# A change to a kernel

A Trainium2 kernel in raw Bass. Each change is traced through the code before it is run; then its result is given, and at the end why.

## The inputs

The reference program's inputs, by name, type and shape:

~~~text
x: float32 [2, 512, 128]
ctx_1024: float32 [2, 77, 128]
L0_xattn_in_proj_w: float32 [384, 128]
L0_xattn_in_proj_b: float32 [384]
L0_xattn_out_w: float32 [128, 128]
L0_xattn_out_b: float32 [128]
L0_xattn_score_w: float32 [1, 128]
L0_xattn_score_b: float32 [1]
L1_xattn_WQ1: float32 [128, 128]
L1_xattn_WK1: float32 [128, 128]
L1_xattn_WV1: float32 [128, 128]
L1_xattn_WQ2: float32 [128, 128]
L1_xattn_WK2: float32 [128, 128]
L1_xattn_WV2: float32 [128, 128]
L1_xattn_W_ff1: float32 [128, 512]
L1_xattn_b_ff1: float32 [512]
L1_xattn_W_ff2: float32 [512, 128]
L1_xattn_b_ff2: float32 [128]
L1_xattn_g1: float32 [128]
L1_xattn_be1: float32 [128]
L1_xattn_g2: float32 [128]
L1_xattn_be2: float32 [128]
L1_xattn_g3: float32 [128]
L1_xattn_be3: float32 [128]
L2_xattn_ln1_g: float32 [128]
L2_xattn_ln1_b: float32 [128]
L2_xattn_sa_wq: float32 [128, 128]
L2_xattn_sa_bq: float32 [128]
L2_xattn_sa_wk: float32 [128, 128]
L2_xattn_sa_bk: float32 [128]
L2_xattn_sa_wv: float32 [128, 128]
L2_xattn_sa_bv: float32 [128]
L2_xattn_sa_wo: float32 [128, 128]
L2_xattn_sa_bo: float32 [128]
L2_xattn_ln2_g: float32 [128]
L2_xattn_ln2_b: float32 [128]
L2_xattn_ca_wq: float32 [128, 128]
L2_xattn_ca_bq: float32 [128]
L2_xattn_ca_wk: float32 [128, 128]
L2_xattn_ca_bk: float32 [128]
L2_xattn_ca_wv: float32 [128, 128]
L2_xattn_ca_bv: float32 [128]
L2_xattn_ca_wo: float32 [128, 128]
L2_xattn_ca_bo: float32 [128]
L2_xattn_ln3_g: float32 [128]
L2_xattn_ln3_b: float32 [128]
L2_xattn_fc1_w: float32 [128, 512]
L2_xattn_fc1_b: float32 [512]
L2_xattn_fc2_w: float32 [512, 128]
L2_xattn_fc2_b: float32 [128]
L3_xattn_ln1_g: float32 [128]
L3_xattn_ln1_b: float32 [128]
L3_xattn_ln2_g: float32 [128]
L3_xattn_ln2_b: float32 [128]
L3_xattn_ln3_g: float32 [128]
L3_xattn_ln3_b: float32 [128]
L3_xattn_a1_wq: float32 [128, 128]
L3_xattn_a1_wk: float32 [128, 128]
L3_xattn_a1_wv: float32 [128, 128]
L3_xattn_a1_wo: float32 [128, 128]
L3_xattn_a1_bo: float32 [128]
L3_xattn_a2_wq: float32 [128, 128]
L3_xattn_a2_wk: float32 [128, 128]
L3_xattn_a2_wv: float32 [128, 128]
L3_xattn_a2_wo: float32 [128, 128]
L3_xattn_a2_bo: float32 [128]
L3_xattn_ff_w1: float32 [128, 1024]
L3_xattn_ff_b1: float32 [1024]
L3_xattn_ff_w2: float32 [512, 128]
L3_xattn_ff_b2: float32 [128]
L3_xattn_d_q1: float32 [1]
L3_xattn_d_k1: float32 [1]
L3_xattn_d_v1: float32 [1]
L3_xattn_d_w1: float32 [1]
L3_xattn_d_q2: float32 [1]
L3_xattn_d_k2: float32 [1]
L3_xattn_d_v2: float32 [1]
L3_xattn_d_w2: float32 [1]
~~~

## The kernel

This version passes the check below. Parts that the changes do not touch are left out, as marked.

~~~python
from contextlib import ExitStack
import numpy as np
import concourse.bass as bass
from concourse import mybir
F32 = mybir.dt.float32
BF16 = mybir.dt.bfloat16
ALU = mybir.AluOpType
ACT = mybir.ActivationFunctionType
AX = mybir.AxisListType.X
P = 128
D = 128
B, N, M = 2, 512, 77
H = 16
DH = D // H
QB = N // P
T = B * QB
NT = B * N
U = B * H
TOPK = 10
FF = 512
FC = FF // P
EPS = 1e-5
MASKED = -1e30
# ... lines 24 to 28 left out
ONE_SCALE = float(np.float32(1.0) / np.sqrt(np.float32(D)))
# ... lines 30 to 39 left out
ROWS = ["L0_bv", "L0_xattn_out_b", "L1_xattn_b_ff2", "L2_xattn_sa_bv", "L2_xattn_sa_bo", "L2_xattn_ca_bv",
# ... lines 41 to 45 left out
SQUARE = ["L1_xattn_WK2", "L1_xattn_WV2", "L2_xattn_ca_wk", "L2_xattn_ca_wv", "L3_xattn_a2_wk", "L3_xattn_a2_wv",
          "L1_xattn_WQ1", "L1_xattn_WK1", "L1_xattn_WV1", "L1_xattn_WQ2",
          "L2_xattn_sa_wq", "L2_xattn_sa_wk", "L2_xattn_sa_wv", "L2_xattn_sa_wo",
          "L2_xattn_ca_wq", "L2_xattn_ca_wo",
# ... lines 50 to 60 stand in the diff
STOP = 3
def rope_tables():
# ... lines 63 to 65 left out
    return np.stack([np.tile(np.concatenate([c, c]), (H, 1)), np.tile(np.concatenate([-s, s]), (H, 1))])
def build(nc, ins, out, stop=99):
    ctx = ExitStack()
    with ctx:
        def sb(name, shape, dt=F32):
            return ctx.enter_context(nc.sbuf_tensor(name, shape, dt))
# ... lines 72 to 78 stand in the diff
            "norm": (["L2.ln1", "L2.ln2", "L2.ln3", "L3.ln1", "L3.ln2", "L3.ln3"], dict(xh=B)),
        }
# ... lines 81 to 85 left out
        def count(stage, signal):
            return shared.get(f"{stage}.{signal}", ("", 0))[1]
        def S(name):
            name = shared.get(name, (name, 0))[0]
            if name not in sems:
# ... lines 91 to 97 stand in the diff
        cols = sb("cols", [P, NCOL])
        rows = sb("rows", [1, len(ROWS), D])
# ... lines 100 to 105 left out
        W = {n: wsq[:, i, :] for i, n in enumerate(SQUARE)}
        l1_w1, l1_w2 = sb("l1_w1", [P, FF]), sb("l1_w2", [P, FC, D])
        l2_w1, l2_w2 = sb("l2_w1", [P, FF]), sb("l2_w2", [P, FC, D])
        l3_w1, l3_w2 = sb("l3_w1", [P, 2 * FF]), sb("l3_w2", [P, FC, D])
        cos_t, sin_t = sb("cos_t", [P, N]), sb("sin_t", [P, N])
# ... lines 111 to 117 stand in the diff
        minus_half = sb("minus_half", [P, QB])
        c255 = sb("c255", [P, P], BF16)
# ... lines 120 to 122 left out
        e_buf = sb("e_buf", [P, 2, 2048])
        t_buf = sb("t_buf", [P, 2, 2048], BF16)
        pt_buf = sb("pt_buf", [P, 2, 512])
        xT = sb("xT", [P, NT])
        xh = sb("xh", [P, T, D])
        ctxT = sb("ctxT", [P, B * M])
        qT, kT = sb("qT", [P, NT]), sb("kT", [P, NT])
        ta, tb = sb("ta", [P, NT]), sb("tb", [P, NT])
# ... lines 131 to 133 left out
        st = sb("st", [P, T, 6])
        mv = sb("mv", [P, T, 2])
        rstd = sb("rstd", [P, T])
# ... lines 137 to 143 stand in the diff
        k_stack = sb("k_stack", [P, U * N], BF16)
# ... lines 145 to 151 stand in the diff
        l0_best = sb("l0_best", [B, 8])
        l0_next = sb("l0_next", [B, 8])
# ... lines 154 to 160 left out
        l0_st = sb("l0_st", [80, 3, 4])
        l0_pt = e_buf[0:M, 1, 1024:1024 + B * H * TOPK]
# ... lines 163 to 177 stand in the diff
            return a[:, i * P:(i + 1) * P]
        def col(name, k=0):
# ... lines 180 to 182 left out
        def sc(k):
            return scalars[:, k:k + 1]
        def half(a, i):
            return a[:, i * N:(i + 1) * N]
        def half_rows(a, i):
            return a[:, i * QB:(i + 1) * QB, :]
# ... lines 189 to 193 left out
        for layer in ("L1", "L2", "L3"):
# ... lines 195 to 203 left out
        def _(sp):
# ... lines 205 to 216 left out
            sp.dma_start(cos_t[:, :], rope_dram[0]).then_inc(S("rope.loaded"), 16)
            sp.dma_start(sin_t[:, :], rope_dram[1]).then_inc(S("rope.loaded"), 16)
            sp.dma_start(spread[:, :, :].rearrange("p n d -> p (n d)"), ins["spread"].broadcast_to([P, len(SPREAD) * D])
                         ).then_inc(S("spread.loaded"), 16)
            for w1, w2, n1, n2 in ((l1_w1, l1_w2, "L1_xattn_W_ff1", "L1_xattn_W_ff2"),
                                   (l2_w1, l2_w2, "L2_xattn_fc1_w", "L2_xattn_fc2_w"),
# ... lines 223 to 244 stand in the diff
            sp.wait_ge(S("out.stored"), 16 * B)
        @block.gpsimd
        def _(pool):
            def select(m, pattern, base, mult, fill, op, src=None):
                return pool.affine_select(out=m, in_=m if src is None else src, compare_op=op, fill=fill, base=base,
                                          pattern=pattern, channel_multiplier=mult)
# ... lines 251 to 257 stand in the diff
            pool.memset(c255[:, :], QMAX).then_inc(S("const.base"), 1)
# ... lines 259 to 289 stand in the diff
            def rstds(name):
                for k in range(B):
                    r = rstd[:, k * QB:(k + 1) * QB]
                    pool.wait_ge(S("ln.mv"), B * ln_index[name] + k + 1)
                    pool.tensor_scalar(r, mv[:, k * QB:(k + 1) * QB, 1], EPS, None, ALU.add).then_inc(S("ln.ve"), 1)
                    pool.wait_ge(S("ln.ve"), B * ln_index[name] + k + 1)
                    pool.tensor_tensor(r, r, minus_half[:, :], ALU.pow).then_inc(S("ln.rstd"), 1)
            def post_norm(name, g, be):
                for k in range(B):
                    pool.wait_ge(S(f"{name}.scaled"), count(name, "scaled") + k + 1)
# ... lines 300 to 302 left out
            pool.wait_ge(S("spread.loaded"), 16)
            for k in range(3):
# ... lines 305 to 314 stand in the diff
                            pool.tensor_tensor(tick[:, p:p + 1], minus_half[:, 0:1], minus_half[:, 0:1], ALU.mult
                                               ).then_inc(S("L3.tick"), 1)
# ... lines 317 to 324 left out
        def _(pe):
# ... lines 326 to 345 left out
                def scores(i):
                    if i >= 2:
                        pe.wait_ge(S("one.exp"), count(name, "exp") + i - 1)
                    n = width(i)
                    mm = pe.matmul(ps[:, 2 + i % 2, 0:n], tile(qT, i), keys(i), start=True, stop=not causal)
                    if causal:
                        mm = pe.matmul(ps[:, 2 + i % 2, n - P:n], ident16[:, :], hide_q[:, :], start=False, stop=True)
                    mm.then_inc(S("one.s"), 1)
                def turn(i):
                    pe.wait_ge(S("one.exp"), count(name, "exp") + i + 1)
                    if i >= 2:
                        pe.wait_ge(S("one.pt"), count(name, "pt") + i - 1)
                    n = width(i)
                    for c in range(0, n, P):
                        w = min(P, n - c)
                        mm = pe.transpose(ps[0:w, 4 + i % 2, c:c + P], e_buf[:, i % 2, c:c + w], ident[:, :])
                    mm.then_inc(S("one.t"), 1)
                def outputs(i):
                    pe.wait_ge(S("one.pt"), count(name, "pt") + i + 1)
                    if i >= 2:
                        pe.wait_ge(S("one.x"), count(name, "x") + i - 1)
                    n = width(i)
                    for c in range(0, n, P):
                        w = min(P, n - c)
                        mm = pe.matmul(ps[:, 6 + i % 2, 0:P], pt_buf[0:w, i % 2, c:c + P], values(i, c // P),
                                       start=(c == 0), stop=(c + P >= n))
                    mm.then_inc(S("one.o"), 1)
# ... lines 373 to 405 left out
            def out_project(name, wo, bo, rows_ready, each=1):
                turn_state(name, xh, rows_ready, each)
                for k in range(B):
                    pe.wait_ge(S("state.T"), state(name, k))
                    for t in range(QB):
                        o = ps[:, 2 + k, t * P:(t + 1) * P]
# ... lines 412 to 417 stand in the diff
                        pe.wait_ge(S("cross.sub"), count(name, "sub") + i)
                    q = tile(q_int if v_dtype == BF16 else qT, i)
                    for g, (h0, n) in enumerate(CROSS_GROUPS):
                        mm = pe.matmul(ps[:, g, 0:n * M], q, keys[:, i // QB, h0:h0 + n, :], start=True, stop=True)
                    mm.then_inc(S("cross.s"), 1)
                def turn(i, c):
                    n = 4 * i + c
                    pe.wait_ge(S("cross.p"), count(name, "p") + i + 1)
                    if n >= 2:
                        pe.wait_ge(S("cross.pt"), count(name, "pt") + n - 1)
                    for j in range(4):
                        h = 4 * c + j
                        mm = pe.transpose(ps[0:M, 3 + c % 2, j * P:(j + 1) * P],
                                          e_buf[:, i % 2, h * M:(h + 1) * M], ident[:, :])
                    mm.then_inc(S("cross.t"), 1)
                def outputs(i, c):
                    n = 4 * i + c
                    pe.wait_ge(S("cross.pt"), count(name, "pt") + n + 1)
                    if c == 0 and i >= 2:
                        pe.wait_ge(S("cross.rows"), count(name, "rows") + i - 1)
                    src = t_buf if v_dtype == BF16 else pt_buf
                    for j in range(4):
                        h = 4 * c + j
                        mm = pe.matmul(ps[:, 6 + i % 2, h * DH:(h + 1) * DH], src[0:M, c % 2, j * P:(j + 1) * P],
                                       values(i // QB)[:, h * DH:(h + 1) * DH], start=True, stop=True)
                    mm.then_inc(S("cross.o"), 1)
                pe.wait_ge(S("cross.q"), count(name, "q") + B)
                for i in range(T + 1):
                    if i < T:
                        scores(i)
                    if i >= 1:
                        for c in range(5):
                            if c < 4:
# ... lines 451 to 457 stand in the diff
                    mm = pe.transpose(ps[:, k, t * P:(t + 1) * P], x[:, k * QB + t, :], ident[:, :])
                mm.then_inc(S("L0.turned"), 1)
            pe.wait_ge(S("cols.loaded"), 16)
            pe.transpose(ps[:, 2, 0:NCOL], col_rows[:, :], ident[0:NCOL, 0:NCOL]).then_inc(S("cols.turned"), 1)
# ... lines 462 to 558 left out
            if stop >= 2:
                turn_state("L2.sa", xh, "L2.ln1.xh")
                qkv("L2.sa", W["L2_xattn_sa_wq"], W["L2_xattn_sa_wk"], W["L2_xattn_sa_wv"], "L2_xattn_sa_bv")
                for n, src in enumerate((qT, kT)):
                    for k in range(B):
# ... lines 564 to 624 stand in the diff
                    project("L2.ca", W["L2_xattn_ca_wq"], k, 2 + k).then_inc(S("L2.ca.q.mm"), 1)
                for k in range(B):
# ... lines 627 to 635 stand in the diff
                turn_state("L3.sa", xh, "L3.ln1.xh")
# ... lines 637 to 697 left out
        def _(act):
            def copy(o, i, sem):
                act.activation(o, i, ACT.Copy).then_inc(S(sem), 1)
# ... lines 701 to 715 left out
            def single_attention(name, width):
                for i in range(T + 1):
                    if i < T:
# ... lines 719 to 721 left out
                        act.activation(e_buf[:, i % 2, 0:width(i)], ps[:, 2 + i % 2, 0:width(i)], ACT.Exp,
                                       bias=stats[:, 1, i:i + 1], scale=ONE_SCALE, accum_out=stats[:, 2, i:i + 1]
# ... lines 724 to 731 left out
            def hidden(name, func, bias):
                for n in range(B * FC):
                    k, c = divmod(n, FC)
# ... lines 735 to 740 stand in the diff
                        act.wait_ge(S("cross.mul"), i)
                        e = e_buf[:, (i - 1) % 2, 0:H * M]
                        act.activation(e, e, ACT.Identity, bias=magic_col[:, :]).then_inc(S("cross.p"), 1)
                    if i < T:
                        act.wait_ge(S("cross.sub"), count(name, "sub") + i + 1)
# ... lines 746 to 788 left out
            if stop >= 2:
# ... lines 790 to 815 stand in the diff
            if stop >= 3:
# ... lines 817 to 862 left out
        def _(dve):
            own = [0]
            def then(ins):
                own[0] += 1
                ins.then_inc(S("dve.own"), 1)
                dve.wait_ge(S("dve.own"), own[0])
# ... lines 869 to 910 left out
            def rotate(dst, raw, swapped, scale, sem, cos=cos_t, sin=sin_t):
                a, b = half_of(dst, ta), half_of(dst, tb)
                dve.scalar_tensor_tensor(a, raw, scale, cos[:, :], ALU.mult, ALU.mult)
                then(dve.scalar_tensor_tensor(b, swapped, scale, sin[:, :], ALU.mult, ALU.mult))
                dve.tensor_tensor(half(dst[0], dst[1]), a, b, ALU.add).then_inc(S(sem), 1)
            def half_of(dst, buf):
                return half(buf, dst[1])
            def quantise(dst, src, tmp, recip_step):
# ... lines 919 to 924 stand in the diff
                    e = e_buf[:, p, 0:H * M].rearrange("p (h m) -> p h m", m=M)
                    dve.wait_ge(S("cross.exp" if quantised else "cross.p"), i + 1)
# ... lines 927 to 933 left out
                def start(i):
# ... lines 935 to 942 left out
                    for g, (h0, n) in enumerate(CROSS_GROUPS):
                        s = ps[:, g, 0:n * M].rearrange("p (h m) -> p h m", m=M)
                        e = e_buf[:, p, h0 * M:(h0 + n) * M].rearrange("p (h m) -> p h m", m=M)
                        ins = dve.tensor_tensor(e, s, cr_max[:, p, h0:h0 + n].unsqueeze(2).broadcast_to([P, n, M]),
                                                ALU.subtract)
                    ins.then_inc(S("cross.sub"), 1)
                for i in range(T + 1):
# ... lines 950 to 953 left out
                    if i >= 1:
# ... lines 955 to 967 left out
                        else:
                            ins = dve.tensor_tensor(xh[:, j, :].rearrange("p (h d) -> p h d", d=DH),
                                                    o.rearrange("p (h d) -> p h d", d=DH),
# ... lines 971 to 976 stand in the diff
            dve.wait_ge(S("cols.turned"), 3)
            dve.tensor_copy(cols[:, :], ps[:, 2, 0:NCOL]).then_inc(S("cols.made"), 1)
            then(dve.tensor_copy(scalars[:, :], ps[:, 2, 64:73]))
            dve.tensor_copy(ctxT[:, :], ps[:, 2, 128:128 + B * M]).then_inc(S("ctxT.made"), 1)
            dve.wait_ge(S("cols.made"), 1)
            dve.tensor_copy(z3[:, 1:2], col("L0_xattn_score_w")).then_inc(S("L0.z3"), 1)
            dve.reciprocal(sders[:, 0:8], scalars[:, 0:8])
            for k in range(2):
                dve.scalar_tensor_tensor(sders[:, 8 + k:9 + k], sc(4 * k), HEAD_SCALE, sc(4 * k + 1),
                                         ALU.mult, ALU.mult)
                ins = dve.tensor_tensor(sders[:, 10 + k:11 + k], sc(4 * k + 2), sc(4 * k + 3), ALU.mult)
# ... lines 988 to 994 left out
            then(dve.match_replace(l0_sc, l0_next[:, :], l0_left, TAKEN))
# ... lines 996 to 1005 stand in the diff
                ins = dve.tensor_tensor(onehot[:, b, :, :], r.unsqueeze(2).broadcast_to([P, QB, TOPK]),
# ... lines 1007 to 1017 left out
            for b in range(B):
                ins = dve.tensor_tensor(
# ... lines 1020 to 1065 left out
            if stop >= 1:
# ... lines 1067 to 1075 left out
                dve.wait_ge(S("L1.ln2.x"), count("L1.ln2", "x") + B)
                add_to_x("L1.ff", 4)
                norm("L1.ln3", "L1.ff.x", 1, to=4)
            if stop >= 2:
# ... lines 1080 to 1137 stand in the diff
            if stop >= 3:
                norm("L3.ln1", "L2.ff.x", 1)
                for k in range(B):
                    dve.wait_ge(S("L3.sa.q.mm"), k + 1)
# ... lines 1142 to 1223 left out
    rows = [a["L0_xattn_in_proj_b"][2 * P:3 * P]] + [a[name] for name in ROWS[1:]]
# ... lines 1225 to 1232 left out
    arrays, ins = {}, {}
    for name, value in given.items():
        arrays[f"in_{name}"] = value
        ins[name] = nc.dram_tensor(f"in_{name}", value.shape, mybir.dt.from_np(value.dtype),
                                   kind="ExternalInput").ap()
# ... lines 1238 to 1241 left out
~~~

## The check

Each version is built for the chip and then run in the instruction-level simulator with its race detector on. The run must end, and the outputs must be finite and agree with the reference within bounds. A version can fail by a data race, a semaphore race, a deadlock, NaN or inf, wrong values, a read of memory that it has not written, or a refusal by the build. The simulator fills memory that was never written with NaN and refuses most reads of bytes that still belong to an earlier tile.

## Change 1, to the kernel above

~~~diff
--- before.py
+++ after.py
@@ -50,11 +50,12 @@
           "L3_xattn_a1_wq", "L3_xattn_a1_wk", "L3_xattn_a1_wv", "L3_xattn_a1_wo",
           "L3_xattn_a2_wq", "L3_xattn_a2_wo"]
 SQUARE_LOAD = 6
-TERMS = [(0, 0), (0, 1), (1, 0), (1, 1), (0, 2), (2, 0), (1, 2), (2, 1)]
-SHIFT_ROW = len(TERMS) * DH
-STACK = SHIFT_ROW + 2
-KEY_TILE_AT = {0: 0, 1: 512, 3: 896, 2: 1024}
-CAUSAL_COLS = 1280
+BANDS = 4
+V = H // BANDS
+BAND = P // BANDS
+VW = DH + 1
+def spare_row(v):
+    return BAND - 1 - DH * v
 HIDDEN = (2, 3, 6, 7)
 DEEP = 4
 CROSS_GROUPS = [(0, 6), (6, 6), (12, 4)]
@@ -72,7 +73,9 @@
         sems = {}
         families = {
             "one": (["L1.sa", "L1.ca"], dict(s=T, exp=T, t=T, pt=T, o=T, m=T, x=T)),
-            "cross": (["L2.ca", "L3.ca"], dict(s=T, sub=T, p=T, t=4 * T, pt=4 * T, o=4 * T, rows=T, q=B)),
+            "heads": (["L2.sa", "L2.ca"], dict(qk=4 * T, max=4 * T, maxT=B * V, qs=B * V, s=8 * T, e=8 * T,
+                                               pv=4 * T, o=B * V, ot=B * V, out=B * V)),
+            "cross": (["L3.ca"], dict(s=T, sub=T, p=T, t=4 * T, pt=4 * T, o=4 * T, rows=T, q=B)),
             "ff": (["L1.ff", "L2.ff", "L3.ff"], dict(h=B * FC, hid=B * FC)),
             "add": (["L1.ff", "L2.ca0", "L2.co", "L2.ff", "L3.ca0", "L3.co", "L3.ff"], dict(o=B, x=B)),
             "postnorm": (["L1.ln1", "L1.ln2", "L1.ln3"], dict(scaled=B, x=B)),
@@ -91,7 +94,6 @@
                 sems[name] = ctx.enter_context(nc.semaphore(name.replace(".", "_")))
             return sems[name]
         rope_dram = nc.inline_tensor(rope_tables(), name="rope_tables").ap()
-        parts_dram = nc.dram_tensor("parts_dram", (2, 3, D, NT), BF16, kind="Internal").ap()
         x = sb("x", [P, T, D])
         ctx_rows = sb("ctx_rows", [M, B, D])
         col_rows = sb("col_rows", [NCOL, P])
@@ -111,7 +113,8 @@
         ident, ident16 = sb("ident", [P, P]), sb("ident16", [P, P], BF16)
         swap = sb("swap", [P, P])
         hide_q = sb("hide_q", [P, P], BF16)
-        hide_k = sb("hide_k", [P, P], BF16)
+        band_mask = sb("band_mask", [P, V])
+        band_one = sb("band_one", [P, V])
         head_mask = sb("head_mask", [P, H])
         ones_row = sb("ones_row", [1, P])
         ranks = sb("ranks", [P, TOPK])
@@ -137,7 +140,9 @@
         kc = sb("kc", [P, 4, B * M])
         vc = sb("vc", [M, 4, B, D])
         vc3 = sb("vc3", [M, B, D], BF16)
-        km2 = sb("km2", [P, B, H, M])
+        km2 = sb("km2", [P, B, V, M])
+        k12 = sb("k12", [P, B, V, M])
+        vc2 = sb("vc2", [M, B, H, VW])
         km3 = sb("km3", [P, B, H, M], BF16)
         stats = sb("stats", [P, 8, 16])
         q_stack = sb("q_stack", [P, U * N], BF16)
@@ -145,7 +150,7 @@
         v_neg = q_stack[:, 3 * NT:4 * NT].rearrange("p (t b d) -> p t b d", b=B, d=D)
         cv = sb("cv", [P, B, D])
         sders = sb("sders", [P, 16])
-        row_recip = sb("row_recip", [P, QB, H])
+        row_recip = sb("row_recip", [P, 2, QB, BANDS])
         cr_max, cr_sum, cr_rec = (sb(n, [P, 2, H]) for n in ("cr_max", "cr_sum", "cr_rec"))
         z3 = sb("z3", [P, 3])
         l0_sc, l0_left, l0_zero, tokrank = (e_buf[0:B, 0, k * N:(k + 1) * N] for k in range(4))
@@ -163,15 +168,18 @@
         l0_od = e_buf[:, 1, 1536:1536 + B * H * TOPK].rearrange("p (b h q) -> p b h q", b=B, h=H)
         l0_ot = sb("l0_ot", [P, B, TOPK])
         l0_ao = sb("l0_ao", [TOPK, B, D])
-        parts = e_buf[:, :, :].rearrange("p a n -> p (a n)")[:, 0:3 * NT].bitcast(BF16).rearrange(
-            "p (s k n) -> p s k n", s=2, k=3)
         q_int, k_int = q_stack[:, 0:NT], q_stack[:, NT:2 * NT]
         v_int = q_stack[:, 2 * NT:3 * NT].rearrange("p (t b d) -> p t b d", b=B, d=D)
         e_units = [e_buf[:, 0, :], e_buf[:, 1, :], q_stack[:, 4 * NT:4 * NT + 4096].bitcast(F32),
                    q_stack[:, 4 * NT + 4096:4 * NT + 8192].bitcast(F32)]
-        v_one = sb("v_one", [P, QB, U, DH + 1])
-        neg_max = sb("neg_max", [P, U * QB])
-        shift = sb("shift", [P, 2, P], BF16)
+        km = q_stack[:, 0:8 * NT].bitcast(F32).rearrange("p (v n) -> p v n", v=V)
+        k1 = q_stack[:, 8 * NT:16 * NT].bitcast(F32).rearrange("p (v n) -> p v n", v=V)
+        q_shift = k_stack[:, 0:8 * NT].bitcast(F32).rearrange("p (b v n) -> p b v n", b=B, v=V)
+        neg_max = k_stack[:, 8 * NT:16 * NT].bitcast(F32)
+        v_one = sb("v_one", [P, QB, B, H, VW])
+        e_ring = [e_buf[:, i // 2, i % 2 * NT:(i % 2 + 1) * NT].rearrange("p (j n) -> p j n", j=2) for i in range(4)]
+        e_ring += [t_buf[:, i, :].bitcast(F32).rearrange("p (j n) -> p j n", j=2) for i in range(2)]
+        o_sb = sb("o_sb", [P, 2, N])
         ps = ctx.enter_context(nc.psum_tensor("ps", [P, 8, 512], F32))
         ps_flat = ps[:, :, :].rearrange("p b c -> p (b c)")
         def tile(a, i):
@@ -223,22 +231,6 @@
                                    (l3_w1, l3_w2, "L3_xattn_ff_w1", "L3_xattn_ff_w2")):
                 sp.dma_start(w1[:, :], ins[n1]).then_inc(S("ffw.loaded"), 16)
                 sp.dma_start(w2[:, :, :], ins[n2].rearrange("(c p) d -> p c d", p=P)).then_inc(S("ffw.loaded"), 16)
-            if stop >= 2:
-                for side, (name, stack) in enumerate((("q", q_stack), ("k", k_stack))):
-                    for part in range(3):
-                        sp.wait_ge(S(f"L2.{name}.parts"), part + 1)
-                        sp.dma_start(parts_dram[side, part], parts[:, side, part, :]).then_inc(S(f"L2.{name}.stored"), 16)
-                    sp.wait_ge(S(f"L2.{name}.stored"), 48)
-                    for s, term in enumerate(TERMS):
-                        for b in range(B):
-                            dst = stack[s * DH:(s + 1) * DH, b * H * N:(b + 1) * H * N]
-                            src = parts_dram[side, term[side], :, b * N:(b + 1) * N]
-                            sp.dma_start(dst.rearrange("d (h n) -> d h n", h=H),
-                                         src.rearrange("(h d) n -> d h n", d=DH)).then_inc(S("L2.stacked"), 16)
-                sp.wait_ge(S("L2.shift"), 2)
-                for r in range(2):
-                    sp.dma_start(q_stack[SHIFT_ROW + r:SHIFT_ROW + r + 1, :].rearrange("o (r c) -> o r c", c=P),
-                                 shift[:, r, :]).then_inc(S("L2.shift.placed"), 16)
             for k in range(B):
                 sp.wait_ge(S(final), count(*final.rsplit(".", 1)) + final_each * (k + 1))
                 sp.dma_start(half_rows(out_dram, k), half_rows(x, k)).then_inc(S("out.stored"), 16)
@@ -251,7 +243,6 @@
             pool.memset(ident[:, :], 0.0).then_inc(S("const.base"), 1)
             pool.memset(ident16[:, :], 0.0).then_inc(S("const.base"), 1)
             pool.memset(hide_q[:, :], 0.0).then_inc(S("const.base"), 1)
-            pool.memset(hide_k[:, :], 0.0).then_inc(S("const.base"), 1)
             pool.memset(head_mask[:, :], 1.0).then_inc(S("const.base"), 1)
             pool.memset(ones_row[:, :], 1.0).then_inc(S("const.base"), 1)
             pool.memset(minus_half[:, :], -0.5).then_inc(S("const.base"), 1)
@@ -259,31 +250,32 @@
             pool.memset(relu_top[:, :], MAGIC + QMAX).then_inc(S("const.base"), 1)
             for r in range(TOPK):
                 pool.memset(ranks[:, r:r + 1], float(r + 1)).then_inc(S("const.base"), 1)
-            pool.wait_ge(S("const.base"), 9 + TOPK)
+            pool.wait_ge(S("const.base"), 8 + TOPK)
             select(ident[:, :], [[-1, P]], 0, 1, 1.0, ALU.not_equal).then_inc(S("const.made"), 1)
             select(ident16[:, :], [[-1, P]], 0, 1, 1.0, ALU.not_equal).then_inc(S("const.made"), 1)
             select(hide_q[:, :], [[-1, P]], 0, 1, MASKED, ALU.is_ge).then_inc(S("const.made"), 1)
-            select(hide_k[:, :], [[1, P]], 0, -1, MASKED, ALU.is_ge).then_inc(S("const.made"), 1)
             select(head_mask[:, :], [[-DH, H]], 0, 1, 0.0, ALU.is_ge).then_inc(S("const.made"), 1)
-            pool.wait_ge(S("const.made"), 5)
+            pool.wait_ge(S("const.made"), 4)
             select(head_mask[:, :], [[DH, H]], DH - 1, -1, 0.0, ALU.is_ge).then_inc(S("const.made"), 1)
             sw, idn = (a[:, :].rearrange("p (h s d) -> p h s d", s=2, d=DH // 2) for a in (swap, ident))
             pool.tensor_copy(sw[:, :, 0, :], idn[:, :, 1, :]).then_inc(S("const.made"), 1)
             pool.tensor_copy(sw[:, :, 1, :], idn[:, :, 0, :]).then_inc(S("const.made"), 1)
-            pool.memset(v_one[:, :, :, DH:DH + 1], 1.0).then_inc(S("stack.ones"), 1)
-            pool.wait_ge(S("stack.ones"), 1)
-            pool.memset(q_stack[SHIFT_ROW:STACK, :].bitcast(F32), 0.0).then_inc(S("stack.ones"), 1)
-            pool.wait_ge(S("stack.ones"), 2)
-            pool.memset(k_stack[SHIFT_ROW:STACK, :], 1.0).then_inc(S("stack.ones"), 1)
+            pool.memset(neg_max[:, :], 0.0).then_inc(S("heads.base"), 1)
+            pool.memset(vc2[:, :, :, DH:DH + 1], 1.0).then_inc(S("heads.base"), 1)
+            pool.memset(v_one[:, :, :, :, DH:DH + 1], 1.0).then_inc(S("heads.base"), 1)
             def masked_keys(dst, src, b):
                 pool.tensor_tensor(dst[:, b, :, :], src[:, b * M:(b + 1) * M].unsqueeze(1).broadcast_to([P, H, M]),
                                    head_mask[:, :].unsqueeze(2).broadcast_to([P, H, M]), ALU.mult
                                    ).then_inc(S("ctx.masked"), 1)
-            pool.wait_ge(S("stack.ones"), 3)
-            pool.wait_ge(S("const.made"), 8)
+            pool.wait_ge(S("const.made"), 7)
+            pool.wait_ge(S("bands.made"), 2)
             pool.wait_ge(S("ctx.rope"), 1)
-            for b in range(B):
-                masked_keys(km2, kc[:, 2, :], b)
+            kc2 = kc[:, 2, :].rearrange("p (b m) -> p b m", b=B)
+            for v in range(V):
+                pool.tensor_scalar(km2[:, :, v, :], kc2, band_mask[:, v:v + 1], 0.0, ALU.mult, ALU.add
+                                   ).then_inc(S("ctx.masked"), 1)
+                pool.tensor_scalar(k12[:, :, v, :], kc2, band_mask[:, v:v + 1], band_one[:, v:v + 1],
+                                   ALU.mult, ALU.add).then_inc(S("ctx.masked"), 1)
             pool.wait_ge(S("ctx.quant"), 2)
             for b in range(B):
                 masked_keys(km3, kc[:, 3, :], b)
@@ -305,10 +297,21 @@
                 if stop >= 1:
                     rstds(f"L1.ln{k + 1}")
                     post_norm(f"L1.ln{k + 1}", 2 * k, 2 * k + 1)
+            def diagonals():
+                for b in range(B):
+                    for v in range(V):
+                        for kb in range(QB):
+                            for pair in range(2):
+                                n = (((b * V + v) * QB) + kb) * 2 + pair
+                                pool.wait_ge(S("heads.e"), count("L2.sa", "e") + n + 1)
+                                e = e_ring[n % len(e_ring)][:, :, 0:P]
+                                select(e, [[0, 2], [1, P]], 0, -1, 0.0, ALU.is_ge).then_inc(S("L2.sa.cut"), 1)
             for layer in ("L2", "L3"):
                 for k in range(3):
                     if stop >= int(layer[1]):
                         rstds(f"{layer}.ln{k + 1}")
+                        if layer == "L2" and k == 0:
+                            diagonals()
                     if layer == "L3" and k == 0 and stop >= 3:
                         def round_unit(u, p):
                             pool.wait_ge(S("L3.recip"), u + 1)
@@ -412,6 +415,70 @@
                         pe.matmul(o, tile(xT, k * QB + t), wo, start=True, stop=False)
                         mm = pe.matmul(o, ones_row[:, :], row(bo), start=False, stop=True)
                     mm.then_inc(S(f"{name}.o"), 1)
+            def head_maxima(name, i, at, n, keys, causal):
+                if i >= 2:
+                    pe.wait_ge(S("heads.max"), count(name, "max") + i - 1)
+                for j in range(BANDS):
+                    r = slice(BAND * j, BAND * (j + 1))
+                    mm = pe.matmul(ps[:, 4 * (i % 2) + j, 0:n], qT[r, at:at + P], keys(r), start=True, stop=not causal)
+                if causal:
+                    for j in range(BANDS):
+                        mm = pe.matmul(ps[:, 4 * (i % 2) + j, n - P:n], ident16[:, :], hide_q[:, :],
+                                       start=False, stop=True)
+                mm.then_inc(S("heads.qk"), 1)
+            def head_shifts(name, quads):
+                pe.wait_ge(S("heads.max"), count(name, "max") + quads)
+                for g in range(B * V):
+                    b, v = divmod(g, V)
+                    for qb in range(QB):
+                        at = ((b * QB + qb) * V + v) * P
+                        mm = pe.transpose(ps[:, g, qb * P:(qb + 1) * P], neg_max[:, at:at + P], ident[:, :])
+                    mm.then_inc(S("heads.maxT"), 1)
+            def head_outputs(name, blocks, rows, keys, values, ready, each):
+                def scores(m):
+                    g, kb = divmod(m, blocks)
+                    b, v = divmod(g, V)
+                    for pair in range(2):
+                        n = 2 * m + pair
+                        slot = n % 3
+                        pe.wait_ge(S("heads.qs"), count(name, "qs") + max(g + 1, 2 * slot + 2))
+                        if n >= 3:
+                            pe.wait_ge(S("heads.e"), count(name, "e") + n - 2)
+                        for j in (2 * pair, 2 * pair + 1):
+                            r = slice(BAND * j, BAND * (j + 1))
+                            mm = pe.matmul(ps[0:rows, 2 * slot + j % 2, 0:N - kb * P], keys(b, v, r, kb),
+                                           q_shift[r, b, v, kb * P:N], start=True, stop=True)
+                        mm.then_inc(S("heads.s"), 1)
+                def outputs(m):
+                    g, kb = divmod(m, blocks)
+                    b, v = divmod(g, V)
+                    pe.wait_ge(S(ready), count(*ready.rsplit(".", 1)) + each * (m + 1))
+                    if m == 0:
+                        pe.wait_ge(S("heads.qs"), count(name, "qs") + B * V)
+                    if kb == 0 and g >= 1:
+                        pe.wait_ge(S("heads.o"), count(name, "o") + g)
+                    for j in range(BANDS):
+                        e = e_ring[(2 * m + j // 2) % len(e_ring)]
+                        mm = pe.matmul(ps[BAND * j:BAND * j + VW, 6, kb * P:N], values(b, v, j, kb),
+                                       e[0:rows, j % 2, 0:N - kb * P], start=(kb == 0), stop=(kb == blocks - 1))
+                    mm.then_inc(S("heads.pv"), 1)
+                def turn(g):
+                    pe.wait_ge(S("heads.o"), count(name, "o") + g + 1)
+                    if g >= 1:
+                        pe.wait_ge(S("heads.out"), count(name, "out") + g)
+                    for qb in range(QB):
+                        mm = pe.transpose(ps[:, 7, qb * P:(qb + 1) * P], o_sb[:, g % 2, qb * P:(qb + 1) * P],
+                                          ident[:, :])
+                    mm.then_inc(S("heads.ot"), 1)
+                last = B * V * blocks
+                for m in range(last + 1):
+                    if m < last:
+                        scores(m)
+                    if m >= 1:
+                        outputs(m - 1)
+                        if (m - 1) % blocks == 0 and m > 1:
+                            turn((m - 1) // blocks - 1)
+                turn(B * V - 1)
             def cross(name, keys, values, v_dtype):
                 def scores(i):
                     if i >= 1:
@@ -451,7 +518,7 @@
                                 turn(i - 1, c)
                             if c >= 1:
                                 outputs(i - 1, c - 1)
-            pe.wait_ge(S("const.made"), 8)
+            pe.wait_ge(S("const.made"), 7)
             pe.wait_ge(S("x.loaded"), 16)
             for k in range(B):
                 for t in range(QB):
@@ -564,61 +631,20 @@
                         pe.wait_ge(S("L2.sa.qk"), 2 * n + k + 1)
                         pe.matmul(ps[:, 2 * n + k, :], swap[:, :], half(src, k), start=True, stop=True
                                   ).then_inc(S("L2.sa.swapped"), 1)
-                pe.wait_ge(S("L2.stacked"), 16 * 2 * B * len(TERMS))
-                pe.wait_ge(S("stack.ones"), 3)
                 pe.wait_ge(S("L2.sa.v"), B)
-                def row_scores(u, p, first=False):
-                    if not first:
-                        pe.wait_ge(S("L2.max"), u - 1)
-                    for qb in range(QB):
-                        n = (qb + 1) * P
-                        pe.matmul(ps[:, 4 * p + qb, 0:n], q_stack[0:STACK, bass.ds(u * N + qb * P, P)],
-                                  k_stack[0:STACK, bass.ds(u * N, n)], start=True, stop=False)
-                        mm = pe.matmul(ps[:, 4 * p + qb, n - P:n], ident16[:, :], hide_q[:, :], start=False, stop=True)
-                    mm.then_inc(S("L2.s"), 1)
-                for p in range(2):
-                    row_scores(p, p, first=True)
-                with pe.Fori(1, U // 2) as i:
-                    for p in range(2):
-                        row_scores(2 * i + p, p)
-                pe.wait_ge(S("L2.max"), U)
-                pe.transpose(ps[:, 0, 0:P], neg_max[:, :], ident[:, :]).then_inc(S("L2.maxT"), 1)
-                pe.wait_ge(S("L2.shift.placed"), 32)
-                def key_scores(u, p, first=False):
-                    if not first:
-                        pe.wait_ge(S("L2.exp"), u - 1)
-                    for kb in (0, 1, 3, 2):
-                        at = 3 * p * 512 + KEY_TILE_AT[kb]
-                        n = N - kb * P
-                        pe.matmul(ps_flat[:, at:at + n], k_stack[0:STACK, bass.ds(u * N + kb * P, P)],
-                                  q_stack[0:STACK, bass.ds(u * N + kb * P, n)], start=True, stop=False)
-                        mm = pe.matmul(ps_flat[:, at:at + P], ident16[:, :], hide_k[:, :], start=False, stop=True)
-                    mm.then_inc(S("L2.st"), 1)
-                def outputs(u, h, p, first=False):
-                    pe.wait_ge(S("L2.exp"), u + 1)
-                    for qb in range(QB):
-                        for kb in range(qb + 1):
-                            e = e_buf[:, p, KEY_TILE_AT[kb] + (qb - kb) * P:KEY_TILE_AT[kb] + (qb - kb + 1) * P]
-                            o = ps[:, 6 + qb // 2, bass.ds((qb % 2) * H * (DH + 1) + h * (DH + 1), DH + 1)]
-                            vv = v_one[:, kb, :, :].rearrange("p u d -> p (u d)")
-                            mm = pe.matmul(o, e, vv[:, bass.ds(u * (DH + 1), DH + 1)],
-                                           start=(kb == 0), stop=(kb == qb))
-                    mm.then_inc(S("L2.pv"), 1)
-                key_scores(0, 0, first=True)
+                pe.wait_ge(S("L2.sa.rope"), 2 * B)
                 for b in range(B):
-                    if b == 1:
-                        pe.wait_ge(S("L2.ca0.rows"), 1)
-                    for p in range(2):
-                        key_scores(b * H + p + 1, 1 - p, first=(b == 0 and p == 0))
-                        outputs(b * H + p, p, p)
-                    with pe.Fori(1, H // 2 - b) as i:
-                        for p in range(2):
-                            key_scores(b * H + 2 * i + p + 1, 1 - p)
-                            outputs(b * H + 2 * i + p, 2 * i + p, p)
-                key_scores(U - 1, 1)
-                outputs(U - 2, H - 2, 0)
-                outputs(U - 1, H - 1, 1)
-                out_project("L2.ca0", W["L2_xattn_sa_wo"], "L2_xattn_sa_bo", "L2.ca0.rows")
+                    for v in range(V):
+                        pe.wait_ge(S("L2.sa.keys"), v + 1)
+                        for qb in range(QB):
+                            n = (qb + 1) * P
+                            head_maxima("L2.sa", (b * V + v) * QB + qb, b * N + qb * P, n,
+                                        lambda r: km[r, v, b * N:b * N + n], True)
+                head_shifts("L2.sa", 4 * T)
+                pe.wait_ge(S("L2.sa.ones"), V)
+                head_outputs("L2.sa", QB, P, lambda b, v, r, kb: k1[r, v, b * N + kb * P:b * N + (kb + 1) * P],
+                             lambda b, v, j, kb: v_one[:, kb, b, V * j + v, :], "L2.sa.cut", 2)
+                out_project("L2.ca0", W["L2_xattn_sa_wo"], "L2_xattn_sa_bo", "L2.sa.out", V)
                 turn_state("L2.ca", xh, "L2.ln2.xh")
                 for k in range(B):
                     pe.wait_ge(S("state.T"), state("L2.ca", k))
@@ -627,9 +653,14 @@
                     pe.wait_ge(S("L2.ca.qraw"), k + 1)
                     pe.matmul(ps[:, 4 + k, :], swap[:, :], half(qT, k), start=True, stop=True
                               ).then_inc(S("L2.ca.swapped"), 1)
-                pe.wait_ge(S("ctx.masked"), 4)
-                cross("L2.ca", km2, lambda b: vc[:, 2, b, :], F32)
-                out_project("L2.co", W["L2_xattn_ca_wo"], "L2_xattn_ca_bo", "L2.ca.rows", QB)
+                pe.wait_ge(S("ctx.masked"), 2 * V + B)
+                pe.wait_ge(S("L2.ca.q"), B)
+                for i in range(T):
+                    head_maxima("L2.ca", i, i * P, V * M, lambda r: km2[r, i // QB, :, :], False)
+                head_shifts("L2.ca", T)
+                head_outputs("L2.ca", 1, M, lambda b, v, r, kb: k12[r, b, v, :],
+                             lambda b, v, j, kb: vc2[:, b, V * j + v, :], "L2.ca.e", 2)
+                out_project("L2.co", W["L2_xattn_ca_wo"], "L2_xattn_ca_bo", "L2.ca.out", V)
                 turn_state("L2.ff", xh, "L2.ln3.xh")
                 feed_forward("L2.ff", l2_w1, l2_w2, "L2_xattn_fc2_b")
             if stop >= 3:
@@ -735,6 +766,15 @@
                     act.wait_ge(S("ff.h"), count(name, "h") + n + 1)
                     act.activation(half(hid[:, c, :], k), ps[:, HIDDEN[n % 4], :], func, bias=col(bias, c)
                                    ).then_inc(S("ff.hid"), 1)
+            def head_exps(name, blocks, rows):
+                for n in range(2 * B * V * blocks):
+                    kb = n // 2 % blocks
+                    act.wait_ge(S("heads.s"), count(name, "s") + n + 1)
+                    if n >= len(e_ring):
+                        act.wait_ge(S("heads.pv"), count(name, "pv") + (n - len(e_ring)) // 2 + 1)
+                    act.activation(e_ring[n % len(e_ring)][0:rows, :, 0:N - kb * P],
+                                   ps[0:rows, 2 * (n % 3):2 * (n % 3) + 2, 0:N - kb * P], ACT.Exp
+                                   ).then_inc(S("heads.e"), 1)
             def cross(name, quantised):
                 for i in range(T + 1):
                     if quantised and i >= 1:
@@ -790,26 +830,15 @@
                 state_out("L2.sa", col("L2_xattn_ln1_g"), col("L2_xattn_ln1_b"))
                 project_out(qT, "L2.sa.q.mm", 2, "L2.sa.qk", col("L2_xattn_sa_bq"))
                 project_out(kT, "L2.sa.k.mm", 4, "L2.sa.qk", col("L2_xattn_sa_bk"))
-                for side, name in enumerate(("q", "k")):
-                    act.wait_ge(S("L2.sa.rope"), B * (side + 1))
-                    copy(parts[:, side, 0, :], ta[:, :], f"L2.{name}.parts")
-                    act.wait_ge(S("L2.rest"), side + 1)
-                    copy(parts[:, side, 1, :], tb[:, :], f"L2.{name}.parts")
-                def exps(u, p, first=False):
-                    act.wait_ge(S("L2.st"), u + 1)
-                    if not first:
-                        act.wait_ge(S("L2.pv"), u - 1)
-                    act.activation(e_buf[:, p, 0:CAUSAL_COLS], ps_flat[:, 3 * p * 512:3 * p * 512 + CAUSAL_COLS],
-                                   ACT.Exp).then_inc(S("L2.exp"), 1)
-                for p in range(2):
-                    exps(p, p, first=True)
-                with act.Fori(1, U // 2) as i:
-                    for p in range(2):
-                        exps(2 * i + p, p)
+                act.wait_ge(S("L2.sa.rope"), 2 * B)
+                for v in range(V):
+                    act.activation(k1[:, v, :], kT[:, :], ACT.Identity, scale=band_mask[:, v:v + 1],
+                                   bias=band_one[:, v:v + 1]).then_inc(S("L2.sa.ones"), 1)
+                head_exps("L2.sa", QB, P)
                 state_out("L2.ca0")
                 state_out("L2.ca", col("L2_xattn_ln2_g"), col("L2_xattn_ln2_b"))
                 project_out(qT, "L2.ca.q.mm", 2, "L2.ca.qraw", col("L2_xattn_ca_bq"))
-                cross("L2.ca", False)
+                head_exps("L2.ca", 1, M)
                 state_out("L2.co")
                 state_out("L2.ff", col("L2_xattn_ln3_g"), col("L2_xattn_ln3_b"))
                 hidden("L2.ff", ACT.Gelu_apprx_tanh, "L2_xattn_fc1_b")
@@ -919,6 +948,26 @@
                 then(dve.tensor_scalar(tmp, src, recip_step, MAGIC, ALU.mult, ALU.add))
                 then(dve.tensor_scalar(tmp, tmp, MAGIC - ZERO_POINT, MAGIC + QMAX - ZERO_POINT, ALU.max, ALU.min))
                 return dve.tensor_scalar(dst, tmp, MAGIC, None, ALU.subtract)
+            def head_shifts(name):
+                for g in range(B * V):
+                    b, v = divmod(g, V)
+                    dve.wait_ge(S("heads.maxT"), count(name, "maxT") + g + 1)
+                    dve.scalar_tensor_tensor(q_shift[:, b, v, :], half(qT, b), band_mask[:, v:v + 1], ps[:, g, :],
+                                             ALU.mult, ALU.add).then_inc(S("heads.qs"), 1)
+            def head_outputs(name, blocks):
+                for g in range(B * V):
+                    b, v = divmod(g, V)
+                    dve.wait_ge(S("heads.pv"), count(name, "pv") + blocks * (g + 1))
+                    if g >= 2:
+                        dve.wait_ge(S("heads.ot"), count(name, "ot") + g - 1)
+                    dve.tensor_copy(o_sb[:, g % 2, :], ps[:, 6, :]).then_inc(S("heads.o"), 1)
+                    dve.wait_ge(S("heads.ot"), count(name, "ot") + g + 1)
+                    o = ps[:, 7, :].rearrange("p (t j c) -> p t j c", t=QB, j=BANDS)
+                    then(dve.reciprocal(row_recip[:, g % 2, :, :], o[:, :, :, DH]))
+                    dve.tensor_tensor(
+                        half_rows(xh, b).rearrange("p t (j v d) -> p t j v d", j=BANDS, v=V)[:, :, :, v, :],
+                        o[:, :, :, 0:DH], row_recip[:, g % 2, :, :].unsqueeze(3).broadcast_to([P, QB, BANDS, DH]),
+                        ALU.mult).then_inc(S("heads.out"), 1)
             def cross(name, quantised):
                 def finish(i):
                     p = i % 2
@@ -971,6 +1020,14 @@
                                                     cr_rec[:, j % 2, :].unsqueeze(2).broadcast_to([P, H, DH]),
                                                     ALU.mult)
                         ins.then_inc(S("cross.rows"), 1)
+            dve.wait_ge(S("const.made"), 7)
+            dve.tensor_reduce(band_mask[:, :], head_mask[:, :].rearrange("p (j v) -> p v j", v=V), AX, ALU.add
+                              ).then_inc(S("bands.made"), 1)
+            for v in range(V):
+                ins = dve.tensor_reduce(band_one[:, v:v + 1],
+                                        ident[:, :].rearrange("p (j c) -> p j c", c=BAND)[:, :, spare_row(v)],
+                                        AX, ALU.add)
+            ins.then_inc(S("bands.made"), 1)
             dve.memset(magic_col[:, :], MAGIC)
             dve.memset(z3[:, :], 0.0)
             then(dve.memset(l0_zero, 0.0))
@@ -996,10 +1053,15 @@
             then(dve.tensor_scalar(l0_sc, l0_sc, TAKEN, None, ALU.is_equal))
             then(dve.tensor_tensor_scan(l0_left, l0_sc, l0_zero, 0.0, ALU.add, ALU.add))
             dve.tensor_tensor(tokrank, l0_left, l0_sc, ALU.mult).then_inc(S("L0.rank"), 1)
+            dve.wait_ge(S("heads.base"), 3)
             for layer in range(4):
                 dve.wait_ge(S("ctx.k"), layer + 1)
-                dve.tensor_copy(vc[:, layer, :, :].rearrange("p b d -> p (b d)"),
-                                ps[0:M, (5, 6, 7, 0)[layer], 160:160 + B * D]).then_inc(S("ctx.v"), 1)
+                src = ps[0:M, (5, 6, 7, 0)[layer], 160:160 + B * D]
+                if layer == 2:
+                    dve.tensor_copy(vc2[:, :, :, 0:DH], src.rearrange("p (b h d) -> p b h d", b=B, d=DH)
+                                    ).then_inc(S("ctx.v"), 1)
+                else:
+                    dve.tensor_copy(vc[:, layer, :, :].rearrange("p b d -> p (b d)"), src).then_inc(S("ctx.v"), 1)
             dve.wait_ge(S("L0.rankT"), 1)
             for b in range(B):
                 r = ps[:, 4, 0:QB * B].rearrange("p (t b) -> p t b", b=B)[:, :, b]
@@ -1080,58 +1142,42 @@
                 norm("L2.ln1", "L1.ln3.x", 1)
                 dve.wait_ge(S("rope.loaded"), 32)
                 for side, (src, scale, name) in enumerate(((qT, HEAD_SCALE, "q"), (kT, 1.0, "k"))):
-                    if side == 1:
-                        dve.wait_ge(S("L2.q.parts"), 3)
                     for k in range(B):
                         dve.wait_ge(S("L2.sa.swapped"), 2 * side + k + 1)
-                        rotate((ta, k), half(src, k), ps[:, 2 * side + k, :],
-                               scale, "L2.sa.rope")
-                    dve.wait_ge(S(f"L2.{name}.parts"), 1)
-                    dve.tensor_tensor(tb[:, :], ta[:, :], parts[:, side, 0, :], ALU.subtract
-                                      ).then_inc(S("L2.rest"), 1)
-                    dve.wait_ge(S("L2.rest"), side + 1)
-                    dve.wait_ge(S(f"L2.{name}.parts"), 2)
-                    dve.tensor_tensor(parts[:, side, 2, :], tb[:, :], parts[:, side, 1, :], ALU.subtract
-                                      ).then_inc(S(f"L2.{name}.parts"), 1)
-                    if side == 0:
-                        for k in range(B):
-                            dve.wait_ge(S("L2.sa.v.mm"), k + 1)
-                            dve.tensor_copy(v_one[:, :, k * H:(k + 1) * H, 0:DH],
-                                            ps[:, 6 + k, :].rearrange("p (t h d) -> p t h d", h=H, d=DH)
-                                            ).then_inc(S("L2.sa.v"), 1)
-                def maxima(u, p):
-                    dve.wait_ge(S("L2.s"), u + 1)
-                    for qb in range(QB):
-                        ins = dve.tensor_reduce(neg_max[:, bass.ds(u * QB + qb, 1)], ps[:, 4 * p + qb, 0:(qb + 1) * P],
-                                                AX, ALU.max, negate=True)
-                    ins.then_inc(S("L2.max"), 1)
-                with dve.Fori(0, U // 2) as i:
-                    for p in range(2):
-                        maxima(2 * i + p, p)
-                dve.wait_ge(S("L2.maxT"), 1)
-                dve.tensor_copy(shift[:, 0, :], ps[:, 0, 0:P]).then_inc(S("L2.shift"), 1)
-                dve.wait_ge(S("L2.shift"), 1)
-                dve.tensor_tensor(shift[:, 1, :], ps[:, 0, 0:P], shift[:, 0, :], ALU.subtract
-                                  ).then_inc(S("L2.shift"), 1)
+                        rotate((src, k), half(src, k), ps[:, 2 * side + k, :], scale, "L2.sa.rope")
+                dve.wait_ge(S("L2.sa.rope"), 2 * B)
+                for v in range(V):
+                    dve.tensor_scalar(km[:, v, :], kT[:, :], band_mask[:, v:v + 1], None, ALU.mult
+                                      ).then_inc(S("L2.sa.keys"), 1)
+                for k in range(B):
+                    dve.wait_ge(S("L2.sa.v.mm"), k + 1)
+                    dve.tensor_copy(v_one[:, :, k, :, 0:DH], ps[:, 6 + k, :].rearrange("p (t h d) -> p t h d", h=H, d=DH)
+                                    ).then_inc(S("L2.sa.v"), 1)
                 for b in range(B):
-                    dve.wait_ge(S("L2.pv"), H * (b + 1))
-                    o = [ps[:, 6 + g, 0:2 * H * (DH + 1)].rearrange("p (t h d) -> p t h d", h=H, d=DH + 1)
-                         for g in range(2)]
-                    for g in range(2):
-                        ins = dve.reciprocal(row_recip[:, 2 * g:2 * g + 2, :], o[g][:, :, :, DH])
-                    then(ins)
-                    for g in range(2):
-                        t = b * QB + 2 * g
-                        ins = dve.tensor_tensor(
-                            xh[:, t:t + 2, :].rearrange("p t (h d) -> p t h d", d=DH), o[g][:, :, :, 0:DH],
-                            row_recip[:, 2 * g:2 * g + 2, :].unsqueeze(3).broadcast_to([P, 2, H, DH]), ALU.mult)
-                    ins.then_inc(S("L2.ca0.rows"), 1)
+                    for v in range(V):
+                        for qb in range(QB):
+                            i = (b * V + v) * QB + qb
+                            dve.wait_ge(S("heads.qk"), count("L2.sa", "qk") + i + 1)
+                            at = ((b * QB + qb) * V + v) * P
+                            nm = neg_max[:, at:at + P].rearrange("p (j c) -> p j c", c=BAND)[:, :, spare_row(v)]
+                            dve.tensor_reduce(nm, ps[:, 4 * (i % 2):4 * (i % 2) + 4, 0:(qb + 1) * P], AX, ALU.max,
+                                              negate=True).then_inc(S("heads.max"), 1)
+                head_shifts("L2.sa")
+                head_outputs("L2.sa", QB)
                 add_to_x("L2.ca0", 2)
                 norm("L2.ln2", "L2.ca0.x", 1)
                 for k in range(B):
                     dve.wait_ge(S("L2.ca.swapped"), k + 1)
                     rotate((qT, k), half(qT, k), ps[:, 4 + k, :], HEAD_SCALE, "L2.ca.q")
-                cross("L2.ca", False)
+                for i in range(T):
+                    dve.wait_ge(S("heads.qk"), count("L2.ca", "qk") + i + 1)
+                    at = i * V * P + spare_row(0)
+                    c = P + spare_row(1) - spare_row(0)
+                    nm = neg_max[:, at:at + V * c].rearrange("p (v c) -> p v c", c=c)[:, :, 0:3 * BAND + 1:BAND]
+                    s = ps[:, 4 * (i % 2):4 * (i % 2) + 4, 0:V * M].rearrange("p j (v m) -> p v j m", v=V)
+                    dve.tensor_reduce(nm, s, AX, ALU.max, negate=True).then_inc(S("heads.max"), 1)
+                head_shifts("L2.ca")
+                head_outputs("L2.ca", 1)
                 add_to_x("L2.co", 2)
                 norm("L2.ln3", "L2.co.x", 1)
                 add_to_x("L2.ff", 4)
~~~

### Trace

1. Hunks in order.
 - Constants: BANDS=4, V=4, BAND=32, VW=9, spare_row(v)=31-8v.
 - `families`: adds "heads" for L2.sa and L2.ca; "cross" keeps L3.ca only.
 - Drops parts_dram, hide_k and shift; adds band_mask, band_one, k12/vc2, o_sb.
 - Views: km/k1 over q_stack, q_shift/neg_max over k_stack, e_ring over e_buf and t_buf.
 - SP: the stacking DMAs go.
 - Pool: const counts 8+TOPK, 4, 7; heads.base; km2/k12; diagonals.
 - PE: head_maxima, head_shifts, head_outputs.
 - ACT: head_exps, k1.
 - DVE: bands, vc2, km, v_one, maxima, shifts, outputs.

2. Pool constants. The remaining memsets are ident, ident16, hide_q, head_mask, ones_row, minus_half, c255 and relu_top, so 8 plus TOPK. The selects give 4, then 1+2 more give 7. The printed waits on const.made in PE, Pool and DVE say 7. Counts agree.

3. Views. NT=1024; q_stack and k_stack each hold U*N=16384 bf16. km is 8192 bf16, or 4096 fp32, which is V*NT. k1 is the other half. q_shift is B*V*N=4096 fp32. neg_max is 4096 fp32, which is B*QB*V*P. The e_ring slots are 1024 fp32 each, four in e_buf and two in t_buf. All fit.
 Space: km2 shrinks from 9856 to 2464 bytes. k12 adds 2464, vc2 1152 and o_sb 4096, while hide_k, shift and the old neg_max go. The total falls.

4. Is the algebra right? band_mask[:, v] is 1 on rows 32j+8v..+7. Spare rows are 31, 23, 15, 7 for v=0..3, each outside its head's rows (0-7, 8-15, 16-23, 24-31). The transpose puts -max on row 32j+spare; `k1` has 1 there. The 32-row dot product gives q·k-max. The L2.ca view has c=120, so v lands at 128v+31-8v; for i=7 the end is 3584+31+480=4095, inside 4096. The values hold. The keys above the diagonal are exponentiated before the cut, but affine_select replaces them and does not multiply.

5. PSUM placement. head_maxima sends row tile j to bank 4*(i%2)+j, so no two row tiles share a bank. In scores, n=3 (j=2, bank 0) follows n=0 (j=0, bank 0) only after `heads.e` count 1. Outputs go to partitions 32j..32j+8 of bank 6, one quadrant per j, and start=True at kb=0 clears only that quadrant, as the Trainium skill's PSUM page states for the zero region. Rows 9-31 of each quadrant are stale but were written by the `head_shifts` transposes into bank 6.

6. Ring. exp n=6 waits pv 1, and outputs(0) read n=0,1; n=8 waits pv 2; the last sa trip, n=63, waits (63-6)//2+1=29, and outputs(28) read n=56,57. Slot 63%6=3 was last used by n=57. This is covered. outputs(m) for sa waits cut 2(m+1), and the cut waits for `heads.e` n+1. Covered too.

7. Names next: does any new "heads" signal coincide with a name already in use? The lookup is `name = shared.get(name, (name, 0))[0]`, and `count` shows that the keys are f"{stage}.{signal}". The new family has stage L2.sa with signal qk, so the key "L2.sa.qk" now exists. Kept code uses that string: `project_out(qT, "L2.sa.q.mm", 2, "L2.sa.qk", ...)`, the same for kT, and `pe.wait_ge(S("L2.sa.qk"), 2 * n + k + 1)`. Before the change this was a semaphore of its own. Now S("L2.sa.qk") is heads.qk, the same object that `mm.then_inc(S("heads.qk"), 1)` raises.

8. Values by hand. project_out's body is left out, but PE waits on this name up to 2*1+1+1=4, so four increments come from ACT, B for qT and B for kT. No earlier increment of heads.qk is printed, and L2.sa is first in its family, so its base is 0. PE must pass the wait for 4 before the last swap, and then waits `L2.sa.rope` 2*B before head_maxima. So heads.qk stands at 4 before the first quad's matmuls.
 DVE: `dve.wait_ge(S("heads.qk"), count("L2.sa", "qk") + i + 1)` is 1 for i=0, 2 for i=1, 3 for i=2, 4 for i=3. All four are met by ACT's increments. For i=4 the value is 5, met by PE's quad 0 rather than quad 4. In general DVE's wait for quad i is met by quad i-4. For i=31 it is 32, met by PE's quad 27. L2.ca starts from count 32 while the semaphore is at 36, so the error persists there.

9. Does anything else order quad 0's reduce after its matmuls? DVE's prior waits are `L2.sa.v.mm` k+1, on the projections. PE then waits `L2.sa.v` and `L2.sa.keys`, which order PE after DVE's copies, not the reduce after PE. DVE goes straight from the v copies to `dve.tensor_reduce(nm, ps[:, 4 * (i % 2):4 * (i % 2) + 4, 0:(qb + 1) * P]...)`. For i=0 it reads banks 0-3, columns 0:128, while PE writes ps[:, 0..3, 0:128] once L2.sa.v reaches B. The back wait in head_maxima, `heads.max` i-1, starts at i=2 and only holds PE behind DVE. Nothing orders the pair. A read and a matmul write in the same bank and quadrant with no order is also the PSUM collision that the Trainium skill's PSUM page warns of.

10. Could it hang or be a semaphore race instead? Waits are met too early, never too late, so the printed counts do not stall. ACT's four increments precede all of PE's through PE's wait for 4, so the order of increments on heads.qk is fixed. The fault is in what the value means, which shows as unordered PSUM access. The stale contents of banks 0-3 are finite swapped projections, so wrong maxima would be a later effect.

11. Other names: L2.ca.q is no longer in cross, rotate raises it B times, and PE waits B; this agrees. "L2.sa.v", "L2.sa.keys", "L2.sa.ones" and "L2.sa.cut" are not in the family. out_project waits on "L2.sa.out" with V per half, and DVE raises it V times per b. These close.

12. Weighing. The name collision on heads.qk is met first, at the first L2.sa maximum, on every schedule, since the missing order does not depend on timing. Wrong maxima come after it. The build finds nothing illegal in the printed operands. The forecast is a data race between DVE's tensor_reduce and PE's matmuls in banks 0-3.

Verdict before the run: it fails with a data race (chance of passing: 4 in 100).

### Result

The version failed with a data race.

~~~text
PsumBankConflict: PSUM bank conflict (core 0): PE WRITE(ps) and the earlier DVE READ(ps) both use PSUM bank 0, partitions 0-31, and nothing orders them: the earlier instruction is DVE instruction #255 and engine PE is only synchronized with DVE instructions through #252.
Prior Instruction I-4793 : DVE TensorReduce wait:S[heads_qk]>=3 out=[dt.float32@k_stack_set+5151:[[8192, 128], [32, 4]]] in=[dt.float32@ps_set:[[4096, 128], [512, 4], [1, 384]]] op=AluOpType.max axis=AxisListType.X negate=True  update:S[heads_max]++1
Current Instruction I-786 :  PE Matmult wait:S[L2_sa_keys]>=1 out=[dt.float32@ps_set:[[4096, 128], [1, 128]]] in=[dt.float32@q_stack_set:[[8192, 32], [1, 128]], dt.float32@qT_set:[[1024, 32], [1, 128]]] start_tensor_calc=True stop_tensor_calc=False tile_size=(32, 128) tile_position=(0, 0) 
~~~

## Trying a fix

Steps 7 to 9 found it. The DVE reduce waiting `heads_qk>=3` is quad 2 (384 columns), released by ACT's `project_out` increments; PE's 128-column write in bank 0, waiting `L2_sa_keys>=1`, is still quad 0. The family signal needs a name that no kept line uses.

~~~diff
--- before.py
+++ after.py
@@ -74,5 +74,5 @@
         families = {
             "one": (["L1.sa", "L1.ca"], dict(s=T, exp=T, t=T, pt=T, o=T, m=T, x=T)),
-            "heads": (["L2.sa", "L2.ca"], dict(qk=4 * T, max=4 * T, maxT=B * V, qs=B * V, s=8 * T, e=8 * T,
+            "heads": (["L2.sa", "L2.ca"], dict(quad=4 * T, max=4 * T, maxT=B * V, qs=B * V, s=8 * T, e=8 * T,
                                                pv=4 * T, o=B * V, ot=B * V, out=B * V)),
             "cross": (["L3.ca"], dict(s=T, sub=T, p=T, t=4 * T, pt=4 * T, o=4 * T, rows=T, q=B)),
@@ -426,5 +426,5 @@
                         mm = pe.matmul(ps[:, 4 * (i % 2) + j, n - P:n], ident16[:, :], hide_q[:, :],
                                        start=False, stop=True)
-                mm.then_inc(S("heads.qk"), 1)
+                mm.then_inc(S("heads.quad"), 1)
             def head_shifts(name, quads):
                 pe.wait_ge(S("heads.max"), count(name, "max") + quads)
@@ -1158,5 +1158,5 @@
                         for qb in range(QB):
                             i = (b * V + v) * QB + qb
-                            dve.wait_ge(S("heads.qk"), count("L2.sa", "qk") + i + 1)
+                            dve.wait_ge(S("heads.quad"), count("L2.sa", "quad") + i + 1)
                             at = ((b * QB + qb) * V + v) * P
                             nm = neg_max[:, at:at + P].rearrange("p (j c) -> p j c", c=BAND)[:, :, spare_row(v)]
@@ -1171,5 +1171,5 @@
                     rotate((qT, k), half(qT, k), ps[:, 4 + k, :], HEAD_SCALE, "L2.ca.q")
                 for i in range(T):
-                    dve.wait_ge(S("heads.qk"), count("L2.ca", "qk") + i + 1)
+                    dve.wait_ge(S("heads.quad"), count("L2.ca", "quad") + i + 1)
                     at = i * V * P + spare_row(0)
                     c = P + spare_row(1) - spare_row(0)
~~~

`L2.sa.qk` is again a semaphore of its own, and `heads.quad` is raised only by PE, once per quad, so each reduce follows its own matmuls. `L2.ca` starts at 32, the number of `L2.sa` quads. One semaphore more is needed. The remaining risk is a later fault in the shifts, the ring or the outputs that this early stop hid; their printed counts and bank waits agree when recounted. Chance of passing: 77 in 100.

The patched version passed the check.

The run confirms the rename: with `heads.quad` raised by PE alone, each reduce follows its own quad's matmuls, and the check passes, though not run on a chip. That the increments came from ACT's `project_out` rests on a body left out, which the try states as fact. The patch cures the fault; the only order added is the one the waits were written for. It gives up no part of the change, and the four hunks work only together.

## Why change 1 failed

A name listed in `shared` resolves to its family's semaphore, and a wait for at least a count does not tell whose increments it counts. The lookup is printed in `S`; the lines that fill `shared` from `families` are left out, and the passing rename bears that reading out. Before the change "L2.sa.qk" was in no family, so it kept a semaphore of its own. The order rule is the message's, and the Trainium skill's PSUM page agrees: a TensorE write and a VectorE read in one bank and quadrant at once raise `PSUM_COLLISION`. A chip would be exposed too (not run).

The trace in hindsight. The forecast of a data race was right. Step 7 decided it by finding the name already in use; step 8 put numbers on it and step 9 showed that nothing orders reduce and matmuls. Steps 7 to 9 hold, as the passing rename bears out. The count of four in step 8 rests on `project_out`, which is left out; a reduce of quad 2 issued before PE's quad 0 supports it. Step 12 places the fault at the first maximum; the message reports the third, by the same cause. Step 5 passes over the causal `ident16` matmul into the same banks, which the patched version keeps and the check accepts.

To carry over. When a change adds signals to a table that maps "stage.signal" to shared semaphores, form every new full name and search the kept code for it. A coincidence merges two counters, so a wait can be met early by the other counter's increments.
